# A change to a kernel

A Trainium2 kernel in Tile for eight cores. Each change is traced through the code before it is run; then its result is given, and at the end why.

## The inputs

From the reference program:

~~~python
kernel_name = 'mk_xattn_ffn_d1_seqx_r4_89651b'
~~~

The reference program's inputs, by name, type and shape, before any split over the cores:

~~~text
x: bfloat16 [4, 512, 256]
ctx_1024: bfloat16 [4, 512, 256]
L0_xattn_Wq: bfloat16 [256, 256]
L0_xattn_bq: bfloat16 [256]
L0_xattn_Wk: bfloat16 [256, 256]
L0_xattn_bk: bfloat16 [256]
L0_xattn_Wv: bfloat16 [256, 256]
L0_xattn_bv: bfloat16 [256]
L0_xattn_Wo: bfloat16 [256, 256]
L0_xattn_bo: bfloat16 [256]
L0_ffn_gate_w: bfloat16 [8, 256]
L0_ffn_gate_b: bfloat16 [8]
L0_ffn_w0: bfloat16 [8, 512, 256]
L0_ffn_b0: bfloat16 [8, 512]
L0_ffn_w1: bfloat16 [8, 512, 256]
L0_ffn_b1: bfloat16 [8, 512]
L0_ffn_w2: bfloat16 [8, 256, 512]
L0_ffn_b2: bfloat16 [8, 256]
~~~

## The kernel

This version passes the check below.

~~~python
import numpy as np
from concourse import bass, mybir
BF = mybir.dt.bfloat16
F16 = mybir.dt.float16
F32 = mybir.dt.float32
ALU = mybir.AluOpType
ACT = mybir.ActivationFunctionType
AX = mybir.AxisListType
ND = 2
GROUP = [list(range(8))]
def input_shard_spec():
    cores = ("core_a", "core_b", "hbm")
    batch = ("core_a", "core_b")
    return {
        "x": (batch, None, None),
        "ctx_1024": (batch, None, None),
        "L0_ffn_w0": (cores, None, None),
        "L0_ffn_w1": (cores, None, None),
        "L0_ffn_w2": (cores, None, None),
    }
def _tables():
    t = np.arange(256)
    blocks = []
    for f in (np.arange(2, 257, 2), np.arange(1, 256, 2)):
        ang = 2 * np.pi * (np.outer(t, f) % 512) / 512
        sin = np.sin(ang)
        sin[:, f == 256] = 0.0
        blocks.append((np.cos(ang), sin, np.where(f == 256, 0.5, 1.0)))
    fwd = np.stack([np.concatenate([c, s], axis=1) for c, s, _ in blocks], axis=1) / 16.0
    fwd = fwd.reshape(2, 128, 2, 256).transpose(1, 0, 2, 3)
    inv = np.stack([(m * w).T / 16.0 for i in range(2) for m, w in ((b[i], b[2]) for b in blocks)], axis=0)
    inv = inv.transpose(1, 0, 2)
    heads = (np.arange(128)[:, None] // 16 == np.arange(8)[None, :]).astype(np.float64)
    heads = np.stack([heads, -heads], axis=1)
    sgn = np.zeros((2, 128, 6, 16))
    for half in range(2):
        for blk, v in enumerate((1, 1 - 2 * half, 1, 1 - 2 * half, -1, 2 * half - 1)):
            sgn[half, :, blk] = 16.0 * v
    first = np.concatenate([fwd.reshape(128, 1024), np.eye(128), heads.reshape(128, 16)], axis=1)
    c = lambda a: np.ascontiguousarray(a).astype(np.float16)
    tri = np.triu(np.ones((128, 128)))
    slots = np.broadcast_to(np.arange(1, 257)[None, :], (128, 256))
    return c(first), c(inv), c(sgn), c(np.concatenate([tri, slots], axis=1))
def kernel(tc, ins, outs):
    nc = tc.nc
    first_np, inv_np, sgn_np, aux_np = _tables()
    first_d = nc.inline_tensor(first_np, name="dft_fwd")
    inv_d = nc.inline_tensor(inv_np, name="dft_inv")
    aux_d = nc.inline_tensor(aux_np, name="slot_tables")
    sgn_d = nc.inline_tensor(sgn_np, name="half_sign")
    ET = mybir.EngineType
    with tc.sbuf_pool(name="sb", bufs=1) as sb, tc.sbuf_pool(name="wk", bufs=3) as wk, tc.psum_pool(
        name="ps", bufs=6
    ) as ps, tc.psum_pool(name="po", bufs=2) as po, tc.manual_schedule(
        engines={ET.PE, ET.Activation, ET.DVE, ET.SP}
    ):
        def bank(shape, dt, name):
            return ps.tile(shape, dt, name=name, tag="b")
        def copy(eng, dst, src):
            if eng is nc.scalar:
                nc.scalar.copy(dst, src)
            else:
                eng.tensor_copy(dst, src)
        x = sb.tile([128, 4, 256], BF, name="x")
        ctx = sb.tile([128, 4, 256], BF, name="ctx")
        first = sb.tile([128, 1168], F16, name="first")
        fwd = first[:, 0:1024].rearrange("p (a e c) -> p a e c", a=2, e=2)
        id16 = first[:, 1024:1152]
        heads = first[:, 1152:1168].rearrange("p (s h) -> p s h", s=2)
        inv = sb.tile([128, 4, 256], F16, name="inv")
        sgn = sb.tile([128, 6, 16], F16, name="sgn")
        aux = sb.tile([128, 384], F16, name="aux")
        tri, slots = aux[:, 0:128], aux[:, 128:384]
        xo = sb.tile([128, 2, 256], BF, name="xo")
        id32 = sb.tile([128, 128], F32, name="id32")
        idneg = sb.tile([16, 16], F16, name="idneg")
        idbf = sb.tile([128, 128], BF, name="idbf")
        wq, wk_, wv, wo = (sb.tile([128, 2, 256], BF, name="nat" + n) for n in "qkvo")
        wnat = [wq, wk_, wv, wo]
        rows = sb.tile([80, 128], BF, name="rows")
        bv = sb.tile([1, 256], BF, name="bv")
        bo = sb.tile([1, 256], BF, name="bo")
        b2 = sb.tile([8, 256], BF, name="b2")
        gbb = sb.tile([128, 8], BF, name="gbb")
        w0n = sb.tile([128, 4, 256], BF, name="w0n")
        w1n = sb.tile([128, 4, 256], BF, name="w1n")
        w2n = sb.tile([128, 2, 512], BF, name="w2n")
        def rows128(ap):
            return ap.rearrange("(a p) d -> p a d", p=128)
        nc.sync.dma_start(out=x[:], in_=rows128(ins["x"][0]))
        nc.scalar.dma_start(out=ctx[:], in_=rows128(ins["ctx_1024"][0]))
        nc.sync.dma_start(out=first[:], in_=first_d[:, :])
        for i, n in ((1, "Wk"), (0, "Wq")):
            nc.sync.dma_start(out=wnat[i][:], in_=rows128(ins["L0_xattn_" + n]))
        nc.sync.dma_start(out=w0n[:], in_=rows128(ins["L0_ffn_w0"][0]))
        nc.sync.dma_start(out=w1n[:], in_=rows128(ins["L0_ffn_w1"][0]))
        nc.sync.dma_start(out=inv[:], in_=inv_d[:, :, :])
        nc.sync.dma_start(out=wv[:], in_=rows128(ins["L0_xattn_Wv"]))
        nc.sync.dma_start(out=w2n[:], in_=rows128(ins["L0_ffn_w2"][0]))
        nc.sync.dma_start(out=rows[0:32], in_=ins["L0_ffn_b0"].rearrange("e (k p) -> (e k) p", p=128))
        nc.sync.dma_start(out=rows[32:64], in_=ins["L0_ffn_b1"].rearrange("e (k p) -> (e k) p", p=128))
        nc.sync.dma_start(out=rows[64:80], in_=ins["L0_ffn_gate_w"].rearrange("e (k p) -> (e k) p", p=128))
        nc.sync.dma_start(out=bv[:], in_=ins["L0_xattn_bv"][None, :])
        half = nc.sync.partition_id() & 1
        nc.sync.dma_start(out=sgn[:], in_=sgn_d[bass.ds(half, 1)].rearrange("o p b h -> (o p) b h"))
        nc.sync.dma_start(out=wo[:], in_=rows128(ins["L0_xattn_Wo"]))
        nc.sync.dma_start(out=xo[:], in_=rows128(ins["x"][0, bass.ds(half * 256, 256), :]))
        nc.sync.dma_start(out=bo[:], in_=ins["L0_xattn_bo"][None, :])
        nc.sync.dma_start(out=aux[:], in_=aux_d[:, :])
        nc.sync.dma_start(out=b2[:], in_=ins["L0_ffn_b2"][:, :])
        nc.sync.dma_start(out=gbb[:], in_=ins["L0_ffn_gate_b"][None, :].broadcast_to([128, 8]))
        warm = sb.tile([128, 256], F16, name="warm")
        nc.vector.memset(warm[:], 0.0)
        eps = sb.tile([128, 1], F32, name="eps")
        nc.vector.memset(eps[:], 1e-5)
        ones = sb.tile([128, 128], F16, name="ones")
        nc.vector.memset(ones[:], 1.0)
        one = ones[:, 0:1]
        row1 = sb.tile([16, 128], F32, name="row1")
        nc.vector.memset(row1[:], 1.0)
        row1b = sb.tile([1, 128], BF, name="row1b")
        nc.vector.memset(row1b[:], 1.0)
        mhalf = sb.tile([128, 2], F32, name="mhalf")
        nc.gpsimd.memset(mhalf[:], -0.5)
        two = sb.tile([128, 2, 8], F32, name="two")
        nc.gpsimd.memset(two[:], 3.0e38)
        tiny = sb.tile([128, 4], F32, name="tiny")
        nc.scalar.activation(tiny[:, 0:1], eps[:], ACT.Sqrt)
        def fill(n):
            p = bank([128, 256], F32, "fill")
            for _ in range(n):
                nc.tensor.matmul(p[:], warm[:, 0:128], warm[:], start=True, stop=True)
        fill(26)
        st = sb.tile([128, 4, 6], F32, name="st")
        mv = sb.tile([128, 4, 2], F32, name="mv")
        sd = sb.tile([128, 4], F32, name="sd")
        rs = sb.tile([128, 4], F32, name="rs")
        nmr = sb.tile([128, 4], F32, name="nmr")
        ceo = sb.tile([128, 2, 2, 256], F16, name="ceo")
        xeo = sb.tile([128, 2, 2, 256], F16, name="xeo")
        xn = sb.tile([128, 4, 256], F16, name="xn")
        nc.gpsimd.tensor_copy(idbf[:], id16)
        nc.gpsimd.tensor_tensor(ceo[:, 1], ctx[:, 0:2], ctx[:, 2:4], ALU.subtract)
        nc.gpsimd.tensor_copy(id32[:], id16)
        nc.gpsimd.tensor_scalar(idneg[:], id16[0:16, 0:16], -1.0, None, ALU.mult)
        for a in range(4):
            nc.vector.bn_stats(st[:, a], x[:, a])
        nc.vector.tensor_tensor(ceo[:, 0], ctx[:, 0:2], ctx[:, 2:4], ALU.add)
        for a in range(4):
            nc.vector.bn_aggr(mv[:, a], st[:, a])
        nc.scalar.activation(sd[:], mv[:, :, 1], ACT.Sqrt, bias=eps[:])
        nc.vector.reciprocal(rs[:], sd[:])
        nc.vector.scalar_tensor_tensor(nmr[:], mv[:, :, 0], -1.0, rs[:], ALU.mult, ALU.mult)
        for a in (2, 3):
            nc.scalar.activation(xn[:, a], x[:, a], ACT.Identity, bias=nmr[:, a : a + 1], scale=rs[:, a : a + 1])
        for a in (0, 1):
            nc.vector.tensor_scalar(xn[:, a], x[:, a], mv[:, a, 0:1], rs[:, a : a + 1], ALU.subtract, ALU.mult)
        nc.vector.tensor_tensor(xeo[:, 0], xn[:, 0:2], xn[:, 2:4], ALU.add)
        nc.vector.tensor_tensor(xeo[:, 1], xn[:, 0:2], xn[:, 2:4], ALU.subtract)
        wT = [sb.tile([128, 2, 256], F16, name="wT%d" % i) for i in range(4)]
        wop = sb.tile([128, 2, 256], BF, name="wop")
        def transpose_w(i, eng):
            pt = bank([128, 2, 2, 128], BF, "pt")
            for a in range(2):
                for b in range(2):
                    src = wop[:, a] if i == 3 else wnat[i][:, a]
                    nc.tensor.transpose(pt[:, b, a], src[:, b * 128 : (b + 1) * 128], idbf[:])
            src, dst = pt[:].rearrange("p b a c -> p b (a c)"), wT[i][:]
            if i == 2:
                src, dst = src.rearrange("p b (h d) -> p b h d", d=16), dst.rearrange("p b (d h) -> p b h d", h=16)
            copy(eng, dst, src)
        xh = sb.tile([128, 2, 2, 2, 128], F16, name="xh")
        ch = sb.tile([128, 2, 2, 2, 128], F16, name="ch")
        def forward(src, dst, engs):
            for k in range(2):
                p = bank([128, 2, 256], F32, "pf")
                for eo in range(2):
                    for a in range(2):
                        nc.tensor.matmul(
                            p[:, eo],
                            src[:, eo, a, k * 128 : (k + 1) * 128],
                            fwd[:, a, eo],
                            start=(a == 0),
                            stop=(a == 1),
                        )
                copy(
                    engs[k],
                    dst[:, k].rearrange("p c e f -> p e c f"),
                    p[:].rearrange("p e (c f) -> p e c f", c=2),
                )
        q = sb.tile([128, 2, 512], F16, name="q")
        kk = sb.tile([128, 2, 512], F16, name="kk")
        v = sb.tile([128, 4, 256], F16, name="v")
        def project(i, src, dst, engs):
            for c in range(2):
                p = bank([128, 512], F32, "pq")
                for k in range(2):
                    nc.tensor.matmul(
                        p[:],
                        wT[i][:, k, c * 128 : (c + 1) * 128],
                        src[:, k].rearrange("p c e f -> p (c e f)"),
                        start=(k == 0),
                        stop=(k == 1),
                    )
                copy(engs[c], dst[:, c], p[:])
        mine = sb.tile([128, 2048], BF, name="mine")
        mine2 = sb.tile([128, 1024], BF, name="mine2")
        every = sb.tile([128, 8, 2048], BF, name="every")
        every2 = sb.tile([128, 8, 1024], BF, name="every2")
        m0 = mine[:, 0:1024].rearrange("p (k h) -> p k h", k=2)
        m1 = mine[:, 1024:2048].rearrange("p (k h) -> p k h", k=2)
        m2 = mine2[:].rearrange("p (k d) -> p k d", k=4)
        def transpose_e(src, dst, na, nb, engs):
            for b in range(nb):
                pt = bank([128, na, 128], BF, "pt")
                for a in range(na):
                    nc.tensor.transpose(pt[:, a], src[:, a, b * 128 : (b + 1) * 128], idbf[:])
                copy(engs[b], dst[:, b, :], pt[:].rearrange("p a c -> p (a c)"))
        forward(ceo, ch, (nc.scalar, nc.scalar))
        transpose_w(1, nc.scalar)
        transpose_w(0, nc.vector)
        forward(xeo, xh, (nc.vector, nc.scalar))
        project(1, ch, kk, (nc.scalar, nc.scalar))
        transpose_e(w0n, m0, 4, 2, (nc.vector, nc.scalar))
        project(0, xh, q, (nc.vector, nc.scalar))
        transpose_e(w1n, m1, 4, 2, (nc.scalar, nc.scalar))
        transpose_w(2, nc.scalar)
        fill(3)
        nc.scalar.activation(tiny[:, 1:2], sd[:, 0:1], ACT.Exp)
        z1 = sb.tile([128, 2, 512], F16, name="z1")
        z2 = sb.tile([128, 2, 512], F16, name="z2")
        pr = bank([128, 4, 16], F32, "pr")
        for c in range(2):
            nc.vector.tensor_mul(z1[:, c], q[:, c], kk[:, c])
            nc.vector.tensor_mul(z2[:, c, 0:256], q[:, c, 0:256], kk[:, c, 256:512])
            nc.vector.tensor_mul(z2[:, c, 256:512], q[:, c, 256:512], kk[:, c, 0:256])
        for c in range(2):
            hs = slice(c * 8, c * 8 + 8)
            for eo in range(2):
                co = slice(eo * 128, eo * 128 + 128)
                si = slice(256 + eo * 128, 256 + eo * 128 + 128)
                nc.tensor.matmul(pr[:, eo, hs], z1[:, c, co], heads[:, 0], start=True, stop=False)
                nc.tensor.matmul(pr[:, eo, hs], z1[:, c, si], heads[:, 0], start=False, stop=True)
                nc.tensor.matmul(pr[:, 2 + eo, hs], z2[:, c, co], heads[:, 1], start=True, stop=False)
                nc.tensor.matmul(pr[:, 2 + eo, hs], z2[:, c, si], heads[:, 0], start=False, stop=True)
        r = sb.tile([128, 4, 16], F16, name="r")
        rneg = sb.tile([128, 2, 16], F16, name="rneg")
        nc.vector.tensor_copy(r[:], pr[:])
        nc.vector.tensor_scalar(rneg[:], pr[:].rearrange("p (c e) h -> p e c h", e=2)[:, 1], -1.0, None, ALU.mult)
        pcs = [bank([16, 256], F32, "pc") for hf in range(2)]
        for hf in range(2):
            for k in range(4):
                lhs = rneg[:, k // 2] if (hf == 1 and k % 2 == 1) else r[:, k]
                nc.tensor.matmul(pcs[hf][:], lhs, inv[:, k, :], start=(k == 0), stop=(k == 3))
        m16 = sb.tile([16, 16], F32, name="m16")
        m8 = sb.tile([16, 8], F32, name="m8")
        for hf in range(2):
            nc.vector.max(m16[:, 8 * hf : 8 * hf + 8], pcs[hf][:])
        nc.vector.max(m8[:], m16[:])
        nm = sb.tile([16, 1], F32, name="nm")
        nc.vector.tensor_scalar(nm[:], m8[:, 0:1], -1.0, None, ALU.mult)
        ex = sb.tile([16, 512], F32, name="ex")
        for hf in range(2):
            nc.scalar.activation(ex[:, hf * 256 : hf * 256 + 256], pcs[hf][:], ACT.Exp, bias=nm[:])
        for g in range(2):
            p = bank([128, 2, 256], F32, "pv")
            for f in range(2):
                for k in range(2):
                    nc.tensor.matmul(p[:, f], ch[:, k, g, f], wT[2][:, k, :], start=(k == 0), stop=(k == 1))
            nc.scalar.copy(v[:, 2 * g : 2 * g + 2], p[:])
        pm = bank([128, 2], F32, "pm")
        for k in range(2):
            for a in range(2):
                nc.tensor.matmul(
                    pm[:, k : k + 1],
                    ceo[:, 0, a, k * 128 : (k + 1) * 128],
                    one,
                    start=(a == 0),
                    stop=(a == 1),
                )
        mctx = sb.tile([128, 2], F16, name="mctx")
        nc.scalar.mul(mctx[:], pm[:], 1.0 / 512)
        nc.gpsimd.tensor_copy(
            wop[:].rearrange("p a (d h) -> p a d h", h=16), wo[:].rearrange("p a (h d) -> p a d h", d=16)
        )
        bvp = sb.tile([1, 256], BF, name="bvp")
        nc.gpsimd.tensor_copy(bvp[:].rearrange("p (d h) -> p d h", h=16), bv[:].rearrange("p (h d) -> p d h", d=16))
        s = sb.tile([16, 512], F16, name="s")
        ssum = sb.tile([16, 2], F32, name="ssum")
        for hf in range(2):
            hs = slice(hf * 256, hf * 256 + 256)
            nc.vector.scalar_tensor_tensor(
                s[:, hs], pcs[hf][:], m8[:, 2:3], ex[:, hs], ALU.is_ge, ALU.mult, accum_out=ssum[:, hf : hf + 1]
            )
        dg = sb.tile([16, 2, 16], F32, name="dg")
        for hf in range(2):
            nc.vector.tensor_scalar(dg[:, hf], id32[0:16, 0:16], ssum[:, hf : hf + 1], None, ALU.mult)
        fill(9)
        pst = bank([128, 2, 2, 16], F32, "pst")
        for eo in range(2):
            for a in range(2):
                nc.tensor.matmul(
                    pst[:, eo, a], s[:, a * 128 : (a + 1) * 128], id16[0:16, 0:16], start=True, stop=False
                )
                nc.tensor.matmul(
                    pst[:, eo, a],
                    s[:, 256 + a * 128 : 384 + a * 128],
                    idneg[:] if eo else id16[0:16, 0:16],
                    start=False,
                    stop=True,
                )
        psum = bank([128, 16], F32, "psum")
        for hf in range(2):
            nc.tensor.matmul(psum[:], row1[:], dg[:, hf], start=(hf == 0), stop=(hf == 1))
        sT = sb.tile([128, 2, 2, 16], F16, name="sT")
        nc.vector.tensor_copy(sT[:], pst[:])
        rsum = sb.tile([128, 16], F32, name="rsum")
        nc.vector.reciprocal(rsum[:], psum[:])
        sgr = sb.tile([128, 6, 16], F32, name="sgr")
        nc.vector.tensor_mul(sgr[:], sgn[:], rsum[:, None, :].broadcast_to([128, 6, 16]))
        psf = bank([128, 4, 16], F32, "psf")
        for cs in range(2):
            for eo in range(2):
                for a in range(2):
                    nc.tensor.matmul(
                        psf[:, 2 * cs + eo],
                        fwd[:, a, eo, cs * 128 : (cs + 1) * 128],
                        sT[:, eo, a],
                        start=(a == 0),
                        stop=(a == 1),
                    )
        sf = sb.tile([128, 6, 16], F16, name="sf")
        nc.vector.tensor_mul(sf[:, 0:4], psf[:], sgr[:, 0:4])
        nc.vector.tensor_mul(sf[:, 4:6], psf[:, 2:4], sgr[:, 4:6])
        pm = bank([128, 2], F32, "pm")
        for c in range(2):
            nc.tensor.matmul(pm[:, c : c + 1], bvp[:, c * 128 : (c + 1) * 128], ones[0:1, 0:1], start=True, stop=False)
            for k in range(2):
                nc.tensor.matmul(
                    pm[:, c : c + 1],
                    wT[2][:, k, c * 128 : (c + 1) * 128],
                    mctx[:, k : k + 1],
                    start=False,
                    stop=(k == 1),
                )
        vb = sb.tile([128, 2], F32, name="vb")
        nc.scalar.copy(vb[:], pm[:])
        transpose_w(3, nc.scalar)
        transpose_e(w2n, m2, 2, 4, (nc.scalar,) * 4)
        with tc.collective(replica_groups=GROUP, shared_outs=[every[:], every2[:]], sems=2) as cc:
            ra, rb = cc.sems
            inc = cc.remote_dma_broadcast_einops(every[:], mine[:], remote_sem=ra, repeat="R p f -> S p R f")
            inc2 = cc.remote_dma_broadcast_einops(every2[:], mine2[:], remote_sem=rb, repeat="R p f -> S p R f")
            cc.wait_inc(ra, inc, acquire=[every[:]])
            cc.wait_inc(rb, inc2, acquire=[every2[:]])
        cols = sb.tile([128, 64], F32, name="cols")
        gw = sb.tile([128, 2, 8], BF, name="gw")
        pt = bank([128, 80], BF, "pt")
        nc.tensor.transpose(pt[:], rows[:], idbf[0:80, 0:80])
        nc.scalar.copy(cols[:], pt[:, 0:64])
        nc.scalar.copy(gw[:], pt[:, 64:80].rearrange("p (e k) -> p k e", k=2))
        nc.scalar.activation(tiny[0:16, 2:3], ex[:, 0:1], ACT.Silu)
        pws = [po.tile([128, 256], F32, name="pw", tag="o") for a in range(2)]
        for a in range(2):
            nc.tensor.matmul(pws[a][:], idbf[:], xo[:, a], start=True, stop=False)
            nc.tensor.matmul(pws[a][:], row1b[:], bo[:], start=False, stop=False)
        y = sb.tile([128, 4, 256], F16, name="y")
        t = sb.tile([128, 4, 256], F16, name="t")
        def dh(ap):
            return ap.rearrange("p e (d h) -> p e d h", h=16)
        def spread(ap):
            return ap[:, :, None, :].broadcast_to([128, 2, 16, 16])
        sr, si, sn = spread(sf[:, 0:2]), spread(sf[:, 2:4]), spread(sf[:, 4:6])
        vr, vi = dh(v[:, 0:2]), dh(v[:, 2:4])
        at = sb.tile([128, 2, 256], F16, name="at")
        pas = [bank([128, 256], F32, "pa") for c in range(2)]
        parts = ((y[:, 0:2], vr, sr, 0), (t[:, 0:2], vi, sn, 0), (y[:, 2:4], vi, sr, 2), (t[:, 2:4], vr, si, 2))
        for i, (dst, vv, ss, k0) in enumerate(parts):
            nc.vector.tensor_mul(dh(dst), vv, ss)
            if i == 2:
                fill(1)
            for c in range(2):
                for k in range(2):
                    nc.tensor.matmul(
                        pas[c][:],
                        dst[:, k, c * 128 : (c + 1) * 128],
                        inv[:, k0 + k, :],
                        start=(i == 0 and k == 0),
                        stop=(i == 3 and k == 1),
                    )
        nc.scalar.activation(at[:, 0], pas[0][:], ACT.Identity, bias=vb[:, 0:1])
        nc.vector.tensor_scalar(at[:, 1], pas[1][:], vb[:, 1:2], None, ALU.add)
        xm = sb.tile([128, 2, 256], F32, name="xm")
        st2 = sb.tile([128, 2, 6], F32, name="st2")
        mv2 = sb.tile([128, 2, 2], F32, name="mv2")
        ve2 = sb.tile([128, 2], F32, name="ve2")
        rs2 = sb.tile([128, 2], F32, name="rs2")
        xn2 = sb.tile([128, 2, 256], F32, name="xn2")
        xtb = sb.tile([128, 2, 256], BF, name="xtb")
        xlo = sb.tile([128, 2, 256], BF, name="xlo")
        fill(4)
        for a in range(2):
            for c in range(2):
                nc.tensor.matmul(
                    pws[a][:], at[:, c, a * 128 : (a + 1) * 128], wT[3][:, c, :], start=False, stop=(c == 1)
                )
            nc.vector.bn_stats(st2[:, a], pws[a][:])
            nc.vector.bn_aggr(mv2[:, a], st2[:, a])
            nc.vector.tensor_scalar(ve2[:, a : a + 1], mv2[:, a, 1:2], 1e-5, None, ALU.add)
            nc.gpsimd.tensor_tensor(rs2[:, a : a + 1], ve2[:, a : a + 1], mhalf[:, 0:1], ALU.pow)
        for a in range(2):
            nc.vector.tensor_scalar(xn2[:, a], pws[a][:], mv2[:, a, 0:1], rs2[:, a : a + 1], ALU.subtract, ALU.mult)
        for a in range(2):
            nc.scalar.copy(xm[:, a], pws[a][:])
        fill(16)
        pxs = [bank([128, 256], F32, "px") for k in range(2)]
        for a in range(2):
            if a == 1:
                fill(3)
            for k in range(2):
                nc.tensor.transpose(
                    pxs[k][:, a * 128 : (a + 1) * 128], xn2[:, a, k * 128 : (k + 1) * 128], id32[:]
                )
        nc.scalar.copy(xtb[:, 0], pxs[0][:])
        nc.vector.tensor_copy(xtb[:, 1], pxs[1][:])
        for k in range(2):
            nc.vector.tensor_sub(xlo[:, k], pxs[k][:], xtb[:, k])
        G = sb.tile([128, 2, 8], F32, name="G")
        gT = sb.tile([8, 2, 128], F16, name="gT")
        lg = sb.tile([128, 2, 8], F32, name="lg")
        g8 = sb.tile([128, 2, 8], F32, name="g8")
        rep = sb.tile([128, 2, 8], F32, name="rep")
        sel = sb.tile([128, 2, 8], F16, name="sel")
        top = sb.tile([128, 2, 8], F32, name="top")
        dd = sb.tile([128, 2], F32, name="dd")
        th = sb.tile([128, 2], F32, name="th")
        w2g = sb.tile([128, 2], F32, name="w2g")
        slot = sb.tile([128, 2, 8], F16, name="slot")
        most = sb.tile([1, 1], mybir.dt.int32, name="most")
        xnb = sb.tile([128, 2, 256], BF, name="xnb")
        for a in range(2):
            nc.gpsimd.tensor_copy(xnb[:, a], xn2[:, a])
        def gate_logits():
            p = bank([128, 2, 8], F32, "pg")
            for a in range(2):
                for i in range(4):
                    xt = (xtb if i < 2 else xlo)[:, i % 2, a * 128 : (a + 1) * 128]
                    nc.tensor.matmul(p[:, a], xt, gw[:, i % 2, :], start=(i == 0), stop=(i == 3))
            nc.vector.tensor_add(lg[:], p[:], gbb[:, None, :].broadcast_to([128, 2, 8]))
            for a in range(2):
                nc.vector.max(g8[:, a], lg[:, a])
            nc.vector.tensor_copy(two[:, :, 0:2], g8[:, :, 0:2])
            for a in range(2):
                nc.vector.match_replace(rep[:, a], two[:, a], lg[:, a], -3.0e38)
            nc.vector.tensor_tensor(sel[:], rep[:], lg[:], ALU.not_equal)
            nc.vector.tensor_sub(dd[:], g8[:, :, 0], g8[:, :, 1])
            nc.scalar.activation(th[:], dd[:], ACT.Tanh, scale=0.5)
        def gate_slots():
            p = bank([128, 3, 8], F32, "pos")
            nc.tensor.matmul(p[:, 0], tri, sel[:, 0], start=True, stop=True)
            nc.tensor.matmul(p[:, 1], ones[:], sel[:, 0], start=True, stop=False)
            nc.tensor.matmul(p[:, 1], tri, sel[:, 1], start=False, stop=True)
            for a in range(2):
                nc.tensor.matmul(p[0:1, 2], one, sel[:, a], start=(a == 0), stop=(a == 1))
            nc.vector.tensor_mul(slot[:], p[:, 0:2], sel[:])
            nc.vector.reduce_max(most[:], p[0:1, 2, ND:8], axis=AX.X)
        def gate_weights():
            nc.vector.tensor_scalar(w2g[:], th[:], -0.5, 0.5, ALU.mult, ALU.add)
            for a in range(2):
                nc.vector.tensor_scalar(
                    top[:, a], lg[:, a], g8[:, a, 0:1], th[:, a : a + 1], ALU.is_equal, ALU.mult
                )
                nc.vector.scalar_tensor_tensor(G[:, a], top[:, a], w2g[:, a : a + 1], sel[:, a], ALU.add, ALU.mult)
        pout = []
        def gate_bias():
            pgt = bank([8, 2, 128], F32, "pgt")
            for a in range(2):
                nc.tensor.transpose(pgt[:, a], G[:, a], id32[:])
            nc.vector.tensor_copy(gT[:], pgt[:])
        def gate_bias2():
            for a in range(2):
                pout.append(po.tile([128, 256], F32, name="pout", tag="o"))
                nc.tensor.matmul(pout[a][:], gT[:, a], b2[:], start=True, stop=False)
        ob = sb.tile([128, 2, 256], BF, name="ob")
        acts = {}
        def weights(e):
            w0T = every[:, e, 0:1024].rearrange("p (k h) -> p k h", k=2)
            w1T = every[:, e, 1024:2048].rearrange("p (k h) -> p k h", k=2)
            return w0T, w1T, every2[:, e].rearrange("p (k d) -> p k d", k=4)
        def hidden(e, j):
            w0T, w1T, _ = weights(e)
            if j == 0:
                acts[e] = wk.tile([128, 4, 256], BF, name="act")
            hb = slice(j * 128, (j + 1) * 128)
            p1 = bank([128, 256], F32, "p1")
            for k in range(2):
                nc.tensor.matmul(p1[:], w1T[:, k, hb], xtb[:, k, :], start=(k == 0), stop=(k == 1))
            sl = wk.tile([128, 256], BF, name="sl")
            nc.scalar.activation(sl[:], p1[:], ACT.Silu, bias=cols[:, 32 + 4 * e + j : 33 + 4 * e + j])
            p0 = bank([128, 256], F32, "p0")
            for k in range(2):
                nc.tensor.matmul(p0[:], w0T[:, k, hb], xtb[:, k, :], start=(k == 0), stop=(k == 1))
            nc.vector.scalar_tensor_tensor(
                acts[e][:, j], p0[:], cols[:, 4 * e + j : 4 * e + j + 1], sl[:], ALU.add, ALU.mult
            )
        yd = {}
        def output(e, a):
            w2T = weights(e)[2]
            pf = bank([128, 256], F32, "pfo")
            for j in range(4):
                nc.tensor.matmul(
                    pf[:], acts[e][:, j, a * 128 : (a + 1) * 128], w2T[:, j, :], start=(j == 0), stop=(j == 3)
                )
            yd[e, a] = wk.tile([128, 256], F16, name="yd")
            nc.scalar.mul(yd[e, a][:], pf[:], G[:, a, e : e + 1])
        def add_dense(e, a):
            nc.tensor.matmul(pout[a][:], id16, yd[e, a][:], start=False, stop=False)
        NC = 8 - ND
        class Pack:
            def __init__(self, first, n):
                self.first, self.n = first, n
                self.P = sb.tile([128, 2, NC, 128], BF, name="P%d" % first)
                self.PG = sb.tile([128, 2, NC, 128], F16, name="PG%d" % first)
                self.W = sb.tile([128, 2, NC, 128], F16, name="W%d" % first)
                self.xe = sb.tile([128, 2, NC, 128], BF, name="xe%d" % first)
                self.acts, self.ye = {}, {}
            def select(self):
                sl = slots[:, self.first : self.first + 128]
                for a in range(2):
                    nc.vector.tensor_tensor(
                        self.P[:, a],
                        sl[:, None, :].broadcast_to([128, NC, 128]),
                        slot[:, a, ND:8, None].broadcast_to([128, NC, 128]),
                        ALU.is_equal,
                    )
            def weigh(self, eng):
                for a in range(2):
                    eng.tensor_tensor(
                        self.PG[:, a], self.P[:, a], G[:, a, ND:8, None].broadcast_to([128, NC, 128]), ALU.mult
                    )
            def gather(self, h, engs):
                es = slice(h * (NC // 2), (h + 1) * (NC // 2))
                for k in range(2):
                    p = bank([128, NC // 2, 128], F32, "px2")
                    for a in range(2):
                        nc.tensor.matmul(
                            p[:], xnb[:, a, k * 128 : (k + 1) * 128], self.P[:, a, es], start=(a == 0), stop=(a == 1)
                        )
                    copy(engs[k], self.xe[:, k, es], p[:])
            def transposes(self, a, eng):
                p = bank([128, NC, 128], F16, "pW")
                for i in range(NC):
                    nc.tensor.transpose(p[:, i], self.PG[:, a, i], id16)
                copy(eng, self.W[:, a], p[:])
            def hidden(self, i):
                e = ND + i
                w0T, w1T, _ = weights(e)
                p1 = bank([128, 4, 128], F32, "p1c")
                p0 = bank([128, 4, 128], F32, "p0c")
                act = self.acts[i] = wk.tile([128, 4, 128], BF, name="actc%d" % self.first)
                sl = wk.tile([128, 4, 128], BF, name="slc%d" % self.first)
                for w, p in ((w1T, p1), (w0T, p0)):
                    for j in range(4):
                        hb = slice(j * 128, (j + 1) * 128)
                        for k in range(2):
                            nc.tensor.matmul(p[:, j], w[:, k, hb], self.xe[:, k, i], start=(k == 0), stop=(k == 1))
                        if p is p1:
                            nc.scalar.activation(
                                sl[:, j], p1[:, j], ACT.Silu, bias=cols[:, 32 + 4 * e + j : 33 + 4 * e + j]
                            )
                        else:
                            nc.vector.scalar_tensor_tensor(
                                act[:, j], p0[:, j], cols[:, 4 * e + j : 4 * e + j + 1], sl[:, j], ALU.add, ALU.mult
                            )
            def output(self, i, eng):
                w2T = weights(ND + i)[2]
                p = bank([128, 256], F32, "py")
                for j in range(4):
                    nc.tensor.matmul(p[:], self.acts[i][:, j], w2T[:, j, :], start=(j == 0), stop=(j == 3))
                self.ye[i] = wk.tile([128, 256], F16, name="ye%d" % self.first)
                copy(eng, self.ye[i][:], p[:])
            def put_back(self, i, dst, start, stop):
                for a in range(2):
                    nc.tensor.matmul(dst[a][:], self.W[:, a, i], self.ye[i][:], start=start, stop=stop)
        main = Pack(0, 128)
        hidden(0, 0)
        hidden(0, 1)
        gate_logits()
        hidden(0, 2)
        gate_slots()
        main.select()
        hidden(0, 3)
        gate_weights()
        main.weigh(nc.gpsimd)
        hidden(1, 0)
        hidden(1, 1)
        main.gather(0, (nc.scalar, nc.vector))
        hidden(1, 2)
        hidden(1, 3)
        output(0, 0)
        output(0, 1)
        gate_bias()
        output(1, 0)
        output(1, 1)
        gate_bias2()
        for e in range(ND):
            for a in range(2):
                add_dense(e, a)
        main.hidden(0)
        main.gather(1, (nc.scalar, nc.vector))
        main.transposes(0, nc.scalar)
        main.transposes(1, nc.vector)
        main.hidden(1)
        main.output(0, nc.scalar)
        main.hidden(2)
        main.output(1, nc.vector)
        main.put_back(0, pout, False, False)
        count = nc.values_load(most[:], engines=[ET.PE, ET.Activation, ET.DVE], min_val=0, max_val=256)
        with tc.If(count > 128):
            more = Pack(128, 128)
            more.select()
            more.weigh(nc.vector)
            for h in range(2):
                more.gather(h, (nc.scalar, nc.vector))
            more.transposes(0, nc.scalar)
            more.transposes(1, nc.vector)
            for i in range(NC):
                more.hidden(i)
                more.output(i, nc.scalar)
                pm = [bank([128, 256], F32, "pmore") for a in range(2)]
                more.put_back(i, pm, True, True)
                for a in range(2):
                    nc.vector.tensor_add(xm[:, a], xm[:, a], pm[a][:])
        for i in range(3, NC):
            main.hidden(i)
            main.output(i - 1, nc.vector if i % 2 else nc.scalar)
            main.put_back(i - 2, pout, False, False)
        main.output(NC - 1, nc.scalar)
        main.put_back(NC - 2, pout, False, False)
        main.put_back(NC - 1, pout, False, True)
        for a in range(2):
            nc.vector.tensor_add(ob[:, a], pout[a][:], xm[:, a])
        res = sb.tile([128, 8, 512], BF, name="res")
        with tc.collective(replica_groups=GROUP, shared_outs=[res[:]], sems=1) as cc:
            (recv,) = cc.sems
            inc = cc.remote_dma_broadcast_einops(
                res[:], ob[:].rearrange("p a d -> p (a d)"), remote_sem=recv, repeat="R p f -> S p R f"
            )
            cc.wait_inc(recv, inc, acquire=[res[:]])
        nc.sync.dma_start(
            out=outs[0].rearrange("b (u a p) d -> p (b u) a d", a=2, p=128),
            in_=res[:].rearrange("p r (a d) -> p r a d", a=2),
        )
~~~

## The check

Each version is built for the chip and then run in the instruction-level simulator with its race detector on. The run must end, and the outputs must be finite and agree with the reference within bounds. A version can fail by a data race, a semaphore race, a deadlock, NaN or inf, wrong values, a read of memory that it has not written, or a refusal by the build. The simulator fills memory that was never written with NaN and refuses most reads of bytes that still belong to an earlier tile. Tile gives a tile its slot at its first write; tiles of one tag take their slots in the order in which the code first writes them, while other ready work may be reordered; a deadlock over slots is found when the kernel is built.

## Change 1, to the kernel above

~~~diff
--- before.py
+++ after.py
@@ -440,6 +440,8 @@
         xnb = sb.tile([128, 2, 256], BF, name="xnb")
         for a in range(2):
             nc.gpsimd.tensor_copy(xnb[:, a], xn2[:, a])
+        slotx = sb.tile([128, 256, 4], F16, name="slotx")
+        nc.gpsimd.tensor_copy(slotx[:], slots[:, :, None].broadcast_to([128, 256, 4]))
         def gate_logits():
             p = bank([128, 2, 8], F32, "pg")
             for a in range(2):
@@ -516,41 +518,47 @@
         def add_dense(e, a):
             nc.tensor.matmul(pout[a][:], id16, yd[e, a][:], start=False, stop=False)
         NC = 8 - ND
+        groups = [range(0, (NC + 1) // 2), range((NC + 1) // 2, NC)]
         class Pack:
-            def __init__(self, first, n):
-                self.first, self.n = first, n
-                self.P = sb.tile([128, 2, NC, 128], BF, name="P%d" % first)
-                self.PG = sb.tile([128, 2, NC, 128], F16, name="PG%d" % first)
+            def __init__(self, first):
+                self.first = first
+                self.P = [sb.tile([128, 2, 128, len(g)], BF, name="P%d_%d" % (first, g[0])) for g in groups]
+                self.PG = [sb.tile([128, 2, 128, len(g)], F16, name="PG%d_%d" % (first, g[0])) for g in groups]
                 self.W = sb.tile([128, 2, NC, 128], F16, name="W%d" % first)
                 self.xe = sb.tile([128, 2, NC, 128], BF, name="xe%d" % first)
                 self.acts, self.ye = {}, {}
-            def select(self):
-                sl = slots[:, self.first : self.first + 128]
+            def select(self, h):
+                n, e0 = len(groups[h]), ND + groups[h][0]
                 for a in range(2):
                     nc.vector.tensor_tensor(
-                        self.P[:, a],
-                        sl[:, None, :].broadcast_to([128, NC, 128]),
-                        slot[:, a, ND:8, None].broadcast_to([128, NC, 128]),
+                        self.P[h][:, a],
+                        slotx[:, self.first : self.first + 128, 0:n],
+                        slot[:, a, None, e0 : e0 + n].broadcast_to([128, 128, n]),
                         ALU.is_equal,
                     )
-            def weigh(self, eng):
+            def weigh(self, h, eng):
+                n, e0 = len(groups[h]), ND + groups[h][0]
                 for a in range(2):
                     eng.tensor_tensor(
-                        self.PG[:, a], self.P[:, a], G[:, a, ND:8, None].broadcast_to([128, NC, 128]), ALU.mult
+                        self.PG[h][:, a],
+                        self.P[h][:, a],
+                        G[:, a, None, e0 : e0 + n].broadcast_to([128, 128, n]),
+                        ALU.mult,
                     )
             def gather(self, h, engs):
-                es = slice(h * (NC // 2), (h + 1) * (NC // 2))
+                n, i0 = len(groups[h]), groups[h][0]
                 for k in range(2):
-                    p = bank([128, NC // 2, 128], F32, "px2")
+                    p = bank([128, 128, n], F32, "px2")
                     for a in range(2):
                         nc.tensor.matmul(
-                            p[:], xnb[:, a, k * 128 : (k + 1) * 128], self.P[:, a, es], start=(a == 0), stop=(a == 1)
+                            p[:], xnb[:, a, k * 128 : (k + 1) * 128], self.P[h][:, a], start=(a == 0), stop=(a == 1)
                         )
-                    copy(engs[k], self.xe[:, k, es], p[:])
+                    copy(engs[k], self.xe[:, k, i0 : i0 + n].rearrange("p e s -> p s e"), p[:])
             def transposes(self, a, eng):
                 p = bank([128, NC, 128], F16, "pW")
-                for i in range(NC):
-                    nc.tensor.transpose(p[:, i], self.PG[:, a, i], id16)
+                for h in range(2):
+                    for i in groups[h]:
+                        nc.tensor.transpose(p[:, i], self.PG[h][:, a, :, i - groups[h][0]], id16)
                 copy(eng, self.W[:, a], p[:])
             def hidden(self, i):
                 e = ND + i
@@ -564,14 +572,12 @@
                         hb = slice(j * 128, (j + 1) * 128)
                         for k in range(2):
                             nc.tensor.matmul(p[:, j], w[:, k, hb], self.xe[:, k, i], start=(k == 0), stop=(k == 1))
-                        if p is p1:
-                            nc.scalar.activation(
-                                sl[:, j], p1[:, j], ACT.Silu, bias=cols[:, 32 + 4 * e + j : 33 + 4 * e + j]
-                            )
-                        else:
-                            nc.vector.scalar_tensor_tensor(
-                                act[:, j], p0[:, j], cols[:, 4 * e + j : 4 * e + j + 1], sl[:, j], ALU.add, ALU.mult
-                            )
+                for j in range(4):
+                    nc.scalar.activation(sl[:, j], p1[:, j], ACT.Silu, bias=cols[:, 32 + 4 * e + j : 33 + 4 * e + j])
+                for j in range(4):
+                    nc.vector.scalar_tensor_tensor(
+                        act[:, j], p0[:, j], cols[:, 4 * e + j : 4 * e + j + 1], sl[:, j], ALU.add, ALU.mult
+                    )
             def output(self, i, eng):
                 w2T = weights(ND + i)[2]
                 p = bank([128, 256], F32, "py")
@@ -582,45 +588,45 @@
             def put_back(self, i, dst, start, stop):
                 for a in range(2):
                     nc.tensor.matmul(dst[a][:], self.W[:, a, i], self.ye[i][:], start=start, stop=stop)
-        main = Pack(0, 128)
+        main = Pack(0)
         hidden(0, 0)
+        gate_logits()
         hidden(0, 1)
-        gate_logits()
+        gate_slots()
+        main.select(0)
         hidden(0, 2)
-        gate_slots()
-        main.select()
         hidden(0, 3)
+        main.gather(0, (nc.scalar, nc.vector))
         gate_weights()
-        main.weigh(nc.gpsimd)
-        hidden(1, 0)
-        hidden(1, 1)
-        main.gather(0, (nc.scalar, nc.vector))
-        hidden(1, 2)
-        hidden(1, 3)
-        output(0, 0)
-        output(0, 1)
+        main.select(1)
+        if ND == 2:
+            for j in range(4):
+                hidden(1, j)
+        main.weigh(0, nc.gpsimd)
+        main.weigh(1, nc.gpsimd)
         gate_bias()
-        output(1, 0)
-        output(1, 1)
+        main.hidden(0)
+        for e in range(ND):
+            output(e, 0)
+            output(e, 1)
+        main.gather(1, (nc.scalar, nc.vector))
+        main.hidden(1)
         gate_bias2()
         for e in range(ND):
             for a in range(2):
                 add_dense(e, a)
-        main.hidden(0)
-        main.gather(1, (nc.scalar, nc.vector))
         main.transposes(0, nc.scalar)
         main.transposes(1, nc.vector)
-        main.hidden(1)
         main.output(0, nc.scalar)
         main.hidden(2)
         main.output(1, nc.vector)
         main.put_back(0, pout, False, False)
         count = nc.values_load(most[:], engines=[ET.PE, ET.Activation, ET.DVE], min_val=0, max_val=256)
         with tc.If(count > 128):
-            more = Pack(128, 128)
-            more.select()
-            more.weigh(nc.vector)
+            more = Pack(128)
             for h in range(2):
+                more.select(h)
+                more.weigh(h, nc.vector)
                 more.gather(h, (nc.scalar, nc.vector))
             more.transposes(0, nc.scalar)
             more.transposes(1, nc.vector)
~~~

### Trace

1. Hunks in order.
 - New tile `slotx` [128,256,4] F16 (2048 B per partition), written by a GpSimd copy of `slots`.
 - `groups` = range(0,3), range(3,6). `P` and `PG` become two tiles each, [128,2,128,3], slot-major.
 - `select`, `weigh`, `gather` and `transposes` take the new layout. `px2` is [128,128,3].
 - `Pack.hidden` runs all 16 matmuls, then four Silu, then four DVE operations.
 - The main sequence is reordered around `gate_logits`, `gather`, the `output` calls and `gate_bias2`. The `If` body selects and weighs per group.

2. Does `slotx` hold what `select` compares? The source is `slots[:, :, None].broadcast_to([128, 256, 4])`, so `slotx[p,s,j]` = s+1. Main reads 0:128 (values 1..128) and `more` reads 128:256 (129..256); the last index 0:3 lies inside 4. `aux` is filled by a DMA, and both operands are SBUF, which GpSimd may touch. Values up to 256 are exact in F16. Tile sees the write of `slotx` before `main.select(0)` reads it, so the DVE operation waits on it.

3. Broadcast shapes: `slot[:, a, None, e0 : e0 + n]` is [128,1,3], broadcast to [128,128,3]. e0 is 2 for h=0 and 5 for h=1, so experts 2..4 and 5..7 are covered and index 8 is never reached. Input 0 is [128,128,3] with steps 4 and 1, and the output is dense. A token not routed has slot 0, which matches none of 1..256. Both SBUF inputs start at partition 0, so the two-quadrant hazard of the VectorE page does not arise.

4. Gather: `self.P[h][:, a]` is 384 contiguous BF elements. The output is 384 fp32 = 1536 B, inside one 2 KiB bank, with start at a=0 and stop at a=1. The evacuation goes to `self.xe[:, k, i0 : i0 + n].rearrange("p e s -> p s e")`, shape [128,128,3] with free steps 1 and 128, matching `p[:]`. Element (s,e) lands at xe[k, i0+e, s], the place that `hidden` reads as `self.xe[:, k, i]`. Dim 0 remains the partition dim.

5. Transposes: `self.PG[h][:, a, :, i - groups[h][0]]` is [128,128] with element step 3. i=0 uses column 0 of group 0, i=2 column 2, i=3 column 0 of group 1, i=5 column 2. The output `p[:, i]` is F16, contiguous, 256 B, and pairs into aligned words, so the narrow-transpose rule of the PSUM page is met. `pW` is 1536 B. Every `PG` column is written by `weigh(0)` and `weigh(1)` before either transpose.

6. `Pack.hidden`: is any partial sum disturbed? Within `p1`, j=0 runs k=0 then k=1 and closes before j=1 starts. Clearing the bank's bits then costs nothing, as data stays put; that is the zero-region rule of the PSUM page. ACT reads `p1` only after the writes that Tile tracks, and PE is then writing `p0`, another bank. All of `sl` is written before the DVE loop reads it.

7. Reads under the new order.
 - `gather(0)` precedes `gate_weights` but needs only `P[0]` and `xnb`; `P[0]` comes from `select(0)`, after `gate_slots`.
 - `output(e, a)` reads `G`, written in `gate_weights`, and `acts[1]`, written by `hidden(1, j)`.
 - `main.hidden(0)` and `main.hidden(1)` read xe rows 0 and 1, both from group 0. `hidden(2)` is group 0 as well; `hidden(3)` comes after `gather(1)`.
 - `gate_bias2` reads `gT`, copied in `gate_bias`.
 Each read has a writer earlier in the code.

8. Slot question: `yd` has four tiles and `wk` has bufs=3. The multiply that writes yd(1,1) must wait until `add_dense(0, 0)` has read yd(0,0). ACT is in code order and stops there. Between `output(1, 1)` and `add_dense` PE now also has `gather(1)`, `main.hidden(1)` and `gate_bias2`. Can PE starve for banks meanwhile?
 Call pfo(1,1) tile n of tag "b". Then px2 is n+1 and n+2, p1c n+3, p0c n+4. With six slots, n+4 needs n-2 = pfo(0,1), n+3 needs pfo(0,0), n+2 needs p0c of hidden(0), n+1 needs its p1c. All four are drained by ACT or DVE work that stands before the stalled multiply. Five banks are held at most, and pfo(1,0) is the sixth and already drained.

9. Can PE depend on the stalled ACT in another way? `hidden(1)` reads xe elements 128..255 of each k half. The blocked ACT copy of `gather(1)` writes xe k=0 elements 384..767, which are disjoint. `P[1]` comes from DVE before that point. `pout` takes the "o" slots of `pws`, whose last readers are the earlier xm copies. `gT` is ahead of the stall on DVE. PE therefore reaches `add_dense(0, 0)`, yd(0,0) is released, ACT resumes, and `add_dense(1, 1)` then finds its operand. The cycle does not close. The following `pW` tiles, n+5 and n+6, come after `add_dense` on PE, so n+6 can wait for pfo(1,1) safely.

10. Early PE/DVE order: DVE runs stt(0,0), logits, stt(0,1), slots, select(0), stt(0,2), stt(0,3), the gather copy, gate_weights, select(1). PE has the same sequence, each item feeding forward. Tanh sits between Silu(0,0) and Silu(0,1) on ACT and waits only for `dd`.

11. Other pools: `actc0` has three slots. acts[3] is first written after `main.output(0, ...)` in PE order, and slc0's fourth tile needs only hidden(0)'s DVE reads. `ye0` keeps its former pattern. The `If` body uses tags P128_0, P128_3 and so on; per h it selects, weighs on DVE, then gathers, and transposes after both. SBUF growth is 2 KiB; `P` and `PG` totals are unchanged at 3072 B each per pack.

12. Weighing: no certain or schedule-dependent fault was met. The riskiest point is the fourth `yd` tile behind a longer PE stretch; it closes because that stretch holds five of `bufs=6` banks and `add_dense(0, 0)` needs nothing from the stalled ACT. The rearranged `xe` write is next and its indices agree. The forecast is a pass.

Verdict before the run: it passes the check (chance of passing: 87 in 100).

### Result

The version passed the check.

## Why change 1 passed

A near version deadlocked:

~~~text
concourse.bass_interp.DeadlockException: Deadlock detected!
Tile PG0_606 (needed by I-728, InstTensorTensor from kernel.py::542) is waiting for a slot of tag 'PG0' (without tag= or offset=, a tile's tag is its name) of pool 'sb' (bufs=1); all of that tag's slots are held by PG0_605.
If the tiles on a line above must be live at the same time, raise bufs= for their tag or give some of them another tag.
Core 0, ins I-838, InstMatmult from kernel.py::561 deadlocked waiting for instruction I-728, InstTensorTensor from kernel.py::542 to complete in instruction I-838
[cut]
~~~

From that version to this one:

~~~diff
--- before.py
+++ after.py
@@ -523,6 +523,6 @@
             def __init__(self, first):
                 self.first = first
-                self.P = [sb.tile([128, 2, 128, len(g)], BF, name="P%d" % first) for g in groups]
-                self.PG = [sb.tile([128, 2, 128, len(g)], F16, name="PG%d" % first) for g in groups]
+                self.P = [sb.tile([128, 2, 128, len(g)], BF, name="P%d_%d" % (first, g[0])) for g in groups]
+                self.PG = [sb.tile([128, 2, 128, len(g)], F16, name="PG%d_%d" % (first, g[0])) for g in groups]
                 self.W = sb.tile([128, 2, NC, 128], F16, name="W%d" % first)
                 self.xe = sb.tile([128, 2, NC, 128], BF, name="xe%d" % first)
~~~

Each pack now has two `PG` tiles that must be live together. `weigh(0)` writes the first and `weigh(1)` the second. Each `transposes(a, ...)` then loops `for h in range(2)` and reads both `self.PG[h]`, so the first tile cannot be released before the second is written. Pool `sb` has `bufs=1`. The line that keeps this right is `name="PG%d_%d" % (first, g[0])`: it makes `PG0_0` and `PG0_3`, two tags with one slot each.

The near version named both tiles `"PG%d" % first`. Its message states the deciding rule: without `tag=` or `offset=`, a tile's tag is its name. `PG0_605` held the only slot and I-728, an `InstTensorTensor`, likely a multiply in `weigh(1)`, waited for it. I-838, an `InstMatmult`, likely a transpose, waited for I-728. The transposes are the readers that would free the slot, so the cycle closes.

`P` shared its name there too but is not named in the message. By the code, its first tile's readers, `gather(0)` and `weigh(0)`, need nothing from `select(1)`, so that slot could pass on (not run on its own).

The fourth `yd` tile on three slots waits for `add_dense(0, 0)`, which PE reaches. A deadlock found while building gives no program.

On a chip. No chip run of this version is shown, and a pass in the simulator leaves that open.

The trace in hindsight. The forecast was right. Its weighing rested on step 8, the `yd` tile behind a longer PE stretch; recounted, the slots hold: n+4 needs n-2, pfo(0,1), and five of six banks are in use. The place where the near version broke was never put as a question: step 1 records "two tiles each" and step 11 lists "tags P128_0, P128_3", but neither says that both `PG` tiles must be live at once with `bufs=1`, nor that the names give them separate slots. The wording of step 8 is loose, since its "now also" takes in `gate_bias2`, which stood between `output(1, 1)` and `add_dense` before the change too. The result settles the slot doubts of steps 8, 9 and 11 for the build and simulator. No step rested on left-out lines.

To carry over. When one tile is split into several in a comprehension or loop in a pool with `bufs=1`, check that tiles which a later step reads together have distinct names or tags, since the name is the default tag.
